# A change to a kernel

A Trainium2 kernel in Tile for eight cores. Each change is traced through the code before it is run; then its result is given, and at the end why.

## The inputs

From the reference program:

~~~python
kernel_name = 'mk_adj_preln_d4_adj_r2_61312c'
~~~

The reference program's inputs, by name, type and shape, before any split over the cores:

~~~text
x: bfloat16 [8, 1024, 256]
adj: bfloat16 [8, 1024, 1024]
nodemask: bfloat16 [8, 1024]
L0_gnn_Wqk: bfloat16 [256, 512]
L0_gnn_Wv: bfloat16 [256, 256]
L1_gnn_Wq: bfloat16 [256, 256]
L1_gnn_bq: bfloat16 [256]
L1_gnn_Wk: bfloat16 [256, 256]
L1_gnn_bk: bfloat16 [256]
L1_gnn_Wv: bfloat16 [256, 256]
L1_gnn_bv: bfloat16 [256]
L1_gnn_Wo: bfloat16 [256, 256]
L1_gnn_bo: bfloat16 [256]
L2_gnn_W1: bfloat16 [512, 256]
L2_gnn_b1: bfloat16 [512]
L2_gnn_gamma: bfloat16 [512]
L2_gnn_beta: bfloat16 [512]
L2_gnn_W2: bfloat16 [256, 512]
L2_gnn_b2: bfloat16 [256]
L3_gnn_Wq_w: bfloat16 [256, 256]
L3_gnn_Wq_b: bfloat16 [256]
L3_gnn_Wk_w: bfloat16 [256, 256]
L3_gnn_Wk_b: bfloat16 [256]
L3_gnn_Wv_w: bfloat16 [256, 256]
L3_gnn_Wv_b: bfloat16 [256]
~~~

## The kernel

This version passes the check below.

~~~python
from concourse import bass, mybir
from concourse.masks import make_identity
from concourse.replica_groups import get_cc_xor_peer_info
BF = mybir.dt.bfloat16
F32 = mybir.dt.float32
ALU = mybir.AluOpType
ACT = mybir.ActivationFunctionType
AX = mybir.AxisListType
ET = mybir.EngineType
N = 1024
D = 256
P = 128
T = N // P
H = 8
HD = D // H
L1_SCALE = 2.0 * HD ** -0.5
NEG = -3.0e38
EPS = 1e-5
LAG = 8
def input_shard_spec():
    b = ("core_a", "core_b", "hbm")
    return {"x": (b, None, None), "adj": (b, None, None), "nodemask": (b, None)}
def kernel(tc, ins, outs):
    nc = tc.nc
    with (
        tc.sbuf_pool(name="const", bufs=1) as cp,
        tc.sbuf_pool(name="work", bufs=3) as wp,
        tc.sbuf_pool(name="att", bufs=4) as ap_,
        tc.psum_pool(name="psS", bufs=2) as psS,
        tc.psum_pool(name="psB", bufs=4) as psB,
        tc.manual_schedule(engines={ET.PE, ET.Activation, ET.DVE, ET.Pool, ET.SP}),
    ):
        build(tc, nc, ins, outs[0], cp, wp, ap_, psS, psB)
def build(tc, nc, ins, out, cp, wp, ap_, psS, psB):
    x_in, adj_in, mask_in = ins["x"], ins["adj"], ins["nodemask"]
    V, S, G_, PE, SP = nc.vector, nc.scalar, nc.gpsimd, nc.tensor, nc.sync
    def ps_small(shape, dtype=F32):
        return psB.tile(shape, dtype, name="b")
    S.preload_act_table_set("natural_log_exp_and_others")
    xb = cp.tile([P, T, D], BF, name="xb", tag="t_xb_qT")
    xpm = cp.tile([P, T, D], BF, name="xpm", tag="t_xpm_h2")
    adjT = cp.tile([P, T, N], BF, name="adjT")
    adj = cp.tile([P, T, N], BF, name="adj", tag="t_adj_ev")
    wqkT = cp.tile([P, 4, D], BF, name="wqkT", tag="t_wqk_W1")
    w0 = cp.tile([P, 2, 2 * D], BF, name="w0", tag="t_w0_W2")
    adj_rows = adj_in[0].rearrange("(p t) k -> t p k", t=T)
    xb_src = x_in[0].rearrange("(t p) d -> p t d", p=P)
    SP.dma_start(out=xb[:, 0:4, :], in_=xb_src[:, 0:4, :])
    S.dma_start(out=w0[:, :, D:2 * D], in_=ins["L0_gnn_Wv"][:, :].rearrange("(a p) o -> p a o", p=P))
    S.dma_start(out=xb[:, 4:8, :], in_=xb_src[:, 4:8, :])
    mrow = cp.tile([T, P], BF, name="mrow")
    S.dma_start(out=mrow[:], in_=mask_in[0].rearrange("(r p) -> r p", p=P))
    for t in range(T):
        SP.dma_start_transpose(out=adjT[:, :, t * P:(t + 1) * P], in_=adj_rows[t])
        if t == 0:
            SP.dma_start_transpose(out=wqkT[:], in_=ins["L0_gnn_Wqk"][:, :])
    S.dma_start(out=xpm[:], in_=x_in[0].rearrange("(p t) d -> p t d", t=T))
    def wT(name, rows, cols, tag=None):
        t = cp.tile([P, cols // P, rows], BF, name=name + "T", tag=tag or name + "T")
        SP.dma_start_transpose(out=t[:], in_=ins[name][:, :])
        return t
    WkT = wT("L1_gnn_Wk", D, D)
    WqT = wT("L1_gnn_Wq", D, D)
    adj_pm = adj_in[0].rearrange("(p t) k -> p t k", t=T)
    SP.dma_start(out=adj[:, 0:2, :], in_=adj_pm[:, 0:2, :])
    WvT = wT("L1_gnn_Wv", D, D)
    SP.dma_start(out=adj[:, 2:8, :], in_=adj_pm[:, 2:8, :])
    WoT = wT("L1_gnn_Wo", D, D)
    V3T = wT("L3_gnn_Wv_w", D, D)
    epsc = cp.tile([P, 1], F32, name="epsc")
    G_.memset(epsc[:], EPS)
    neghalf = cp.tile([P, 1], F32, name="neghalf")
    G_.memset(neghalf[:], -0.5)
    ident = cp.tile([P, P], BF, name="ident")
    make_identity(nc, ident[:])
    mpm = cp.tile([P, T], BF, name="mpm")
    G_.dma_start(out=mpm[:], in_=mask_in[0].rearrange("(p t) -> p t", t=T))
    vec = cp.tile([22, P], BF, name="vec")
    r = 0
    for v, n in [
        (ins["L1_gnn_bq"], 2), (ins["L1_gnn_bk"], 2), (ins["L1_gnn_bv"], 2),
        (ins["L2_gnn_b1"], 4), (ins["L2_gnn_gamma"], 4), (ins["L2_gnn_beta"], 4),
        (ins["L3_gnn_Wq_b"], 2), (ins["L3_gnn_Wk_b"], 2),
    ]:
        src = v[0, :] if len(v.shape) == 2 else v[:]
        G_.dma_start(out=vec[r:r + n, :], in_=src.rearrange("(r p) -> r p", p=P))
        r += n
    mpmf = cp.tile([P, T], F32, name="mpmf")
    G_.tensor_copy(mpmf[:], mpm[:])
    identf = cp.tile([P, P], F32, name="identf")
    make_identity(nc, identf[:])
    ones_mat = cp.tile([P, P], F32, name="ones_mat")
    G_.memset(ones_mat[:], 1.0)
    mean_mat = cp.tile([P, P], BF, name="mean_mat")
    G_.memset(mean_mat[:], 1.0 / 512)
    hmask = cp.tile([P, 4], F32, name="hmask")
    G_.memset(hmask[:], 0.0)
    for j in range(4):
        G_.memset(hmask[32 * j:32 * j + 32, j:j + 1], 1.0)
    def bc_load(name):
        t = cp.tile([P, D], BF, name=name + "_bc")
        G_.dma_start(out=t[:], in_=ins[name][:].partition_broadcast(P))
        return t
    Wq3 = cp.tile([P, 2, D], BF, name="Wq3")
    Wk3 = cp.tile([P, 2, D], BF, name="Wk3")
    NQ = 4
    qTz = cp.tile([P, 4, 2, NQ * P], BF, name="qTz")
    def rstd(dst, var, scale=1.0):
        S.activation(dst, var, ACT.Ln, bias=epsc[:], scale=scale)
        S.activation(dst, dst, ACT.Exp, scale=-0.5)
    def tr_pair(xn, hT, t, slots, eng="s"):
        ps = ps_small([P, 2, 2 * P], BF)
        for k in range(2):
            for a in range(2):
                PE.transpose(ps[:, a, k * P:(k + 1) * P], xn[:, t + k, a * P:(a + 1) * P], ident[:])
        if not slots:
            if eng == "v":
                V.tensor_scalar_max(hT[:, :, t * P:(t + 2) * P], ps[:], 0.0)
            else:
                S.activation(hT[:, :, t * P:(t + 2) * P], ps[:], ACT.Relu)
            return
        for a in range(2):
            o = hT[:, a, :].rearrange("p (q t) -> p t q", t=T)[:, t:t + 2, :]
            i = ps[:, a, :].rearrange("p (t q) -> p t q", t=2)
            if eng == "v" or eng == "vs" and a == 0:
                V.tensor_copy(o, i)
            else:
                S.copy(o, i)
    def warm(n):
        ps = psS.tile([P, N], F32, name="s")
        for _ in range(n):
            PE.matmul(ps[:, 0:512], ident[:], xb[:, 0:2, :], start=True, stop=True)
    def stats_all(ts, src, mv):
        prev = None
        for t in ts:
            st = wp.tile([P, 6], F32, name="bnst", bufs=6)
            V.bn_stats(st[:], src(t))
            if prev is not None:
                V.bn_aggr(mv[:, prev[0], :], prev[1][:])
            prev = (t, st)
        V.bn_aggr(mv[:, prev[0], :], prev[1][:])
    def neg_mean(eng, nm, mv, rs, ts):
        if eng is V:
            V.scalar_tensor_tensor(nm[:, ts], mv[:, ts, 0], -1.0, rs[:, ts], ALU.mult, ALU.mult)
            return
        for t in range(ts.start, ts.stop):
            eng.tensor_scalar(nm[:, t:t + 1], mv[:, t, 0:1], rs[:, t:t + 1], -1.0, ALU.mult, ALU.mult)
    def relu_ln(dst, src, rs, nm, t):
        S.activation(dst, src, ACT.Relu, bias=nm[:, t:t + 1], scale=rs[:, t:t + 1])
    mv0 = cp.tile([P, T, 2], F32, name="mv0")
    rs0 = cp.tile([P, T], F32, name="rs0")
    xn0 = cp.tile([P, T, D], BF, name="xn0", tag="t_xn")
    hm = cp.tile([P, T, D], BF, name="hm", tag="t_hm_z2")
    h0T = cp.tile([P, 2, N], BF, name="h0T", tag="t_hT")
    nm0 = cp.tile([P, T], F32, name="nm0")
    maskT = cp.tile([P, T], F32, name="maskT")
    def hm0(eng, t):
        eng.tensor_scalar(hm[:, t, :], xn0[:, t, :], 0.0, maskT[:, t:t + 1], ALU.max, ALU.mult)
    stats_all(range(0, 4), lambda t: xb[:, t, :], mv0)
    rstd(rs0[:, 0:4], mv0[:, 0:4, 1])
    mps = ps_small([P, T], BF)
    PE.transpose(mps[:], mrow[:], ident[0:T, 0:T])
    stats_all(range(4, 6), lambda t: xb[:, t, :], mv0)
    V.tensor_copy(maskT[:], mps[:])
    neg_mean(V, nm0, mv0, rs0, slice(0, 4))
    stats_all(range(6, 8), lambda t: xb[:, t, :], mv0)
    for t in range(2):
        relu_ln(xn0[:, t, :], xb[:, t, :], rs0, nm0, t)
    rstd(rs0[:, 4:8], mv0[:, 4:8, 1])
    for t in range(2, 4):
        relu_ln(xn0[:, t, :], xb[:, t, :], rs0, nm0, t)
    hm0(V, 0)
    hm0(V, 1)
    for t in range(4, T):
        V.tensor_scalar(
            xn0[:, t, :], xb[:, t, :], mv0[:, t, 0:1], rs0[:, t:t + 1], ALU.subtract, ALU.mult
        )
        if t > 4:
            hm0(V, t - 1)
    hm0(V, 7)
    for t in range(2, 4):
        hm0(V, t)
    G_.memset(qTz[:], 0.0)
    bo_bc, b2_bc, bv3_bc = bc_load("L1_gnn_bo"), bc_load("L2_gnn_b2"), bc_load("L3_gnn_Wv_b")
    for w, n in ((Wq3, "L3_gnn_Wq_w"), (Wk3, "L3_gnn_Wk_w")):
        G_.dma_start(out=w[:], in_=ins[n][:, :].rearrange("(a p) d -> p a d", p=P))
    warm(8)
    tr_pair(xn0, h0T, 0, False)
    warm(2)
    tr_pair(xn0, h0T, 2, False)
    for a in range(2):
        ps = ps_small([P, D])
        for tb in range(2):
            PE.matmul(
                ps[:], wqkT[:, tb, a * P:(a + 1) * P], wqkT[:, 2 + tb, :], start=tb == 0, stop=tb == 1
            )
        S.copy(w0[:, a, 0:D], ps[:])
    tr_pair(xn0, h0T, 4, False)
    warm(1)
    tr_pair(xn0, h0T, 6, False, "v")
    HT = cp.tile([P, T, N], BF, name="HT", tag="t_HT_wt3")
    HB = cp.tile([P, T, N], BF, name="HB", tag="t_HB_rr")
    x = cp.tile([P, T, D], F32, name="x")
    wl = cp.tile([P, T], F32, name="wl")
    be = cp.tile([P, T], F32, name="be")
    h0T_s = h0T[:].rearrange("p a (q t) -> p a t q", t=T)
    qts = {}
    def q_mm(t):
        ps = ps_small([P, D])
        for a in range(2):
            PE.matmul(ps[:], h0T_s[:, a, t, :], w0[:, a, 0:D], start=a == 0, stop=a == 1)
        qts[t] = wp.tile([P, D], F32, name="qt", tag="qt", bufs=3)
        S.activation(qts[t][:], ps[:], ACT.Copy, scale=mpmf[:, t:t + 1])
    v0 = {}
    def hb(eng, *es):
        for e in es:
            if eng is S:
                S.activation(HB[:, e, :], HT[:, e, :], ACT.Copy, scale=be[:, e:e + 1])
            else:
                eng.tensor_scalar_mul(HB[:, e, :], HT[:, e, :], be[:, e:e + 1])
    def v_mm(*ts):
        for t in ts:
            if t % 4 == 0:
                v0[t // 4] = psS.tile([P, 4, D], F32, name="s")
            for a in range(2):
                PE.matmul(v0[t // 4][:, t % 4, :], h0T_s[:, a, t, :], w0[:, a, D:2 * D], start=a == 0, stop=a == 1)
    for t in range(T):
        ps = ps_small([P, D])[:] if t % 2 else psS.tile([P, N], F32, name="s")[:, 0:D]
        for j in range(T):
            PE.matmul(ps, adjT[:, j, t * P:(t + 1) * P], hm[:, j, :], start=j == 0, stop=j == T - 1)
        if t == 0:
            q_mm(0)
        if t == 2:
            vps = ps_small([P, 22], BF)
            PE.transpose(vps[:], vec[:], ident[0:22, 0:22])
            vT = cp.tile([P, 22], F32, name="vT")
            S.copy(vT[:], vps[:])
        if t + 1 < T:
            q_mm(t + 1)
        junk = wp.tile([P, D], BF, name="junk", bufs=2)
        V.tensor_tensor_reduce(
            out=junk[:], in0=ps, in1=qts[t][:], scale=1.0 / 16, scalar=0.0,
            op0=ALU.mult, op1=ALU.add, accum_out=wl[:, t:t + 1],
        )
        for e in ((0, 1), (2, 3), (4,), (5,), (6,), (7,), (), ())[t]:
            V.tensor_scalar(
                HT[:, e, :], adjT[:, e, :], 0.0, 0.0, ALU.not_equal, ALU.add, accum_out=be[:, e:e + 1]
            )
        if t in (1, 5):
            b4 = be[:, t - 1:t + 3]
            V.tensor_scalar_max(b4, b4, 1.0)
            V.reciprocal(b4, b4)
        if t == 1:
            hb(G_, 0, 1)
        if t == 2:
            hb(S, 2)
        if t == 3:
            hb(S, 3)
        if t == 6:
            hb(S, 6)
            hb(V, 4, 5)
    bqT, bkT, bvT = vT[:, 0:2], vT[:, 2:4], vT[:, 4:6]
    b1T, gamT, betT = vT[:, 6:10], vT[:, 10:14], vT[:, 14:18]
    b3qT = vT[:, 18:20]
    b3b = cp.tile([P, 2], BF, name="b3b")
    G_.tensor_copy(b3b[:], b3qT)
    v_mm(0, 1, 2, 3)
    wmx = cp.tile([P, 1], F32, name="wmx")
    V.reduce_max(wmx[:], wl[:], axis=AX.X)
    hb(V, 7)
    psm = ps_small([P, P])
    PE.matmul(psm[:], wmx[:].to_broadcast([P, P]), identf[:], start=True, stop=True)
    v_mm(4, 5, 6, 7)
    ngm = cp.tile([P, 1], F32, name="ngm")
    V.tensor_reduce(ngm[:], psm[:], axis=AX.X, op=ALU.max, negate=True)
    we = cp.tile([P, T], F32, name="we")
    wes = cp.tile([P, 1], F32, name="wes")
    S.activation(we[:], wl[:], ACT.Exp, bias=ngm[:], scale=1.0, accum_out=wes[:])
    psz = ps_small([P, 1])
    PE.matmul(psz[:], ones_mat[:], wes[:], start=True, stop=True)
    sm = cp.tile([P, T], F32, name="sm")
    rz0 = cp.tile([P, 1], F32, name="rz0")
    V.reciprocal(rz0[:], psz[:])
    V.tensor_scalar_mul(sm[:], we[:], rz0[:])
    Gm = cp.tile([P, T, N], BF, name="Gm")
    def g_work():
        for m in range(T):
            c0 = m * P
            while c0 < N:
                w = min(512, N - c0)
                ps = ps_small([P, w])
                for e in range(T):
                    PE.matmul(
                        ps[:], HT[:, e, m * P:(m + 1) * P], HB[:, e, c0:c0 + w], start=e == 0, stop=e == T - 1
                    )
                    if e == T - 1:
                        S.copy(Gm[:, m, c0:c0 + w], ps[:])
                        c0 += w
                        if c0 == N and m < T - 1:
                            SP.dma_start_transpose(
                                out=Gm[:, m + 1:T, m * P:(m + 1) * P], in_=Gm[:, m, (m + 1) * P:N]
                            )
                    yield
                yield
    gw = g_work()
    hn1 = cp.tile([P, T, D], BF, name="hn1", tag="t_xn")
    h1T = cp.tile([P, 2, N], BF, name="h1T", tag="t_hT")
    mv1 = cp.tile([P, T, 2], F32, name="mv1")
    rs1 = cp.tile([P, T], F32, name="rs1")
    nm1 = cp.tile([P, T], F32, name="nm1")
    kT = cp.tile([P, 2, N], BF, name="kT", tag="t_kT")
    qT = cp.tile([P, 2, N], BF, name="qT", tag="t_xb_qT")
    def nat(dst, m, half):
        return dst[:, m, :].rearrange("p (q t) -> p t q", t=T)[:, 4 * half:4 * half + 4, :]
    def proj(W, hT, m, half):
        ps = ps_small([P, 512])
        for a in range(2):
            PE.matmul(
                ps[:].rearrange("p (t q) -> p t q", t=4), W[:, a, m * P:(m + 1) * P], nat(hT, a, half),
                start=a == 0, stop=a == 1,
            )
        return ps
    def k_proj(W, bias, dst, hT, m, half, eng):
        ps = proj(W, hT, m, half)[:].rearrange("p (t q) -> p t q", t=4)
        if eng == "v":
            V.tensor_scalar_add(nat(dst, m, half), ps, bias[:, m:m + 1])
        else:
            S.activation(nat(dst, m, half), ps, ACT.Identity, bias=bias[:, m:m + 1])
    def q_proj(W, bias, dst, hT, m, half, eng):
        ps = proj(W, hT, m, half)
        o = dst[:, m, half * 512:(half + 1) * 512]
        if eng == "v":
            V.tensor_scalar_add(o, ps[:], bias[:, m:m + 1])
        else:
            S.activation(o, ps[:], ACT.Identity, bias=bias[:, m:m + 1])
    def q_strips(j, t, n):
        js = slice(32 * j, 32 * j + 32)
        b = (t % NQ) * P
        G_.dma_start(out=qTz[js, j, :, b:b + n * P], in_=qT[js, :, t * P:(t + n) * P])
    def q_mask(h):
        V.tensor_scalar_mul(qTz[:, h % 4, h // 4, 0:P], qT[:, h // 4, 0:P], hmask[:, h % 4:h % 4 + 1])
    sts = {}
    def s_mm(u):
        t, h = u // H, u % H
        sts[u] = psS.tile([P, N], F32, name="s")
        for half in range(2):
            hs = slice(half * 512, (half + 1) * 512)
            PE.matmul(sts[u][:, hs], qTz[:, h % 4, h // 4, (t % NQ) * P:(t % NQ + 1) * P], kT[:, h // 4, hs], start=True, stop=True)
    bst = {}
    def ln1_add(*ts):
        for k in ts:
            V.scalar_tensor_tensor(
                x[:, k, :], v0[k // 4][:, k % 4, :], sm[:, k:k + 1], xpm[:, k, :], ALU.mult, ALU.add
            )
    def ln1_add_pool(k):
        S.activation(x[:, k, :], v0[k // 4][:, k % 4, :], ACT.Copy, scale=sm[:, k:k + 1])
        G_.tensor_add(x[:, k, :], x[:, k, :], xpm[:, k, :])
    def ln1_hv(*ks):
        for k in ks:
            V.tensor_scalar(hn1[:, k, :], x[:, k, :], mv1[:, k, 0:1], rs1[:, k:k + 1], ALU.subtract, ALU.mult)
        for k in ks:
            V.tensor_scalar_max(hn1[:, k, :], hn1[:, k, :], 0.0)
    def ln1_bn(t):
        for k in (t, t + 1):
            bst[k] = wp.tile([P, 6], F32, name="bnst", bufs=6)
            V.bn_stats(bst[k][:], x[:, k, :])
    def ln1_ag(t):
        for k in (t, t + 1):
            V.bn_aggr(mv1[:, k, :], bst[k][:])
        rstd(rs1[:, t:t + 2], mv1[:, t:t + 2, 1])
    def ln1_h(t):
        neg_mean(G_, nm1, mv1, rs1, slice(t, t + 2))
        for k in (t, t + 1):
            relu_ln(hn1[:, k, :], x[:, k, :], rs1, nm1, k)
    def g_fill(n):
        for _ in range(n):
            next(gw)
    dnc = cp.tile([P, T], F32, name="dnc")
    dnr = cp.tile([P, N], F32, name="dnr")
    dn_ps = []
    def dn_part(t):
        if t == 0:
            dn_ps.append(ps_small([P, T]))
        for e in range(T):
            PE.matmul(
                dn_ps[0][:, t:t + 1], HT[:, e, t * P:(t + 1) * P], adjT[:, e, 0:1], start=e == 0, stop=e == T - 1
            )
    dnw = cp.tile([P, 2, T], F32, name="dnw")
    def dn_col():
        V.tensor_single_scalar(dnw[:, 1, :], dnw[:, 0, :], 0.0, ALU.is_gt)
        V.tensor_scalar_max(dnc[:], dnw[:, 0, :], 1e-37)
        V.reciprocal(dnc[:], dnc[:])
        G_.tensor_mul(dnc[:], dnc[:], dnw[:, 1, :])
    def dn_row(n):
        ps = ps_small([P, 2 * P])
        for k in range(2):
            t = n * 2 + k
            PE.matmul(
                ps[:, k * P:(k + 1) * P], dnc[:, t:t + 1].to_broadcast([P, P]), identf[:], start=True, stop=True
            )
        S.copy(dnr[:, n * 256:(n + 1) * 256], ps[:])
    M3 = cp.tile([P, 2, D], BF, name="M3")
    b3T = cp.tile([P, 2], F32, name="b3T")
    def l3_fold():
        ps = ps_small([P, 2, D])
        for m in range(2):
            for o in range(2):
                PE.matmul(ps[:, m, :], Wq3[:, o, m * P:(m + 1) * P], Wk3[:, o, :], start=o == 0, stop=o == 1)
        S.copy(M3[:], ps[:])
        ps = ps_small([P, 2])
        for m in range(2):
            for o in range(2):
                PE.matmul(
                    ps[:, m:m + 1], Wk3[:, o, m * P:(m + 1) * P], b3b[:, o:o + 1], start=o == 0, stop=o == 1
                )
        S.copy(b3T[:], ps[:])
    ln1_add_pool(6)
    ln1_add_pool(7)
    g_fill(9)
    for t in range(T):
        dn_part(t)
    ln1_add(0, 1)
    ln1_bn(0)
    ln1_add(2)
    ln1_ag(0)
    ln1_add(3)
    ln1_bn(2)
    ln1_h(0)
    ln1_add(4)
    ln1_ag(2)
    ln1_add(5)
    ln1_bn(4)
    S.copy(dnw[:, 0, :], dn_ps[0][:])
    tr_pair(hn1, h1T, 0, True)
    g_fill(7)
    neg_mean(G_, nm1, mv1, rs1, slice(2, 4))
    ln1_ag(4)
    relu_ln(hn1[:, 2, :], x[:, 2, :], rs1, nm1, 2)
    ln1_bn(6)
    v1 = cp.tile([P, T, H, HD + 1], BF, name="v1", tag="t_v")
    G_.memset(v1[:, :, :, HD:HD + 1], 1.0)
    def v_proj(kt2, eng):
        ps = ps_small([P, 2, D])
        for k in range(2):
            for a in range(2):
                PE.matmul(
                    ps[:, k, :], h1T[:, a, (2 * kt2 + k) * P:(2 * kt2 + k + 1) * P], WvT[:, a, :], start=a == 0, stop=a == 1
                )
        o, i = v1[:, 2 * kt2:2 * kt2 + 2, :, 0:HD], ps[:].rearrange("p k (h d) -> p k h d", h=H)
        if eng == "v":
            V.tensor_copy(o, i)
        else:
            S.copy(o, i)
    ln1_ag(6)
    relu_ln(hn1[:, 3, :], x[:, 3, :], rs1, nm1, 3)
    tr_pair(hn1, h1T, 2, True)
    ln1_hv(4, 5)
    ln1_hv(6, 7)
    tr_pair(hn1, h1T, 4, True)
    g_fill(2)
    tr_pair(hn1, h1T, 6, True, "v")
    k_proj(WkT, bkT, kT, h1T, 0, 0, "s")
    q_proj(WqT, bqT, qT, h1T, 0, 0, "v")
    warm(2)
    k_proj(WkT, bkT, kT, h1T, 0, 1, "s")
    for h in range(4):
        q_mask(h)
    v_proj(0, "v")
    dn_col()
    s_mm(0)
    s_mm(1)
    q_proj(WqT, bqT, qT, h1T, 1, 0, "s")
    k_proj(WkT, bkT, kT, h1T, 1, 0, "s")
    k_proj(WkT, bkT, kT, h1T, 1, 1, "s")
    c1 = cp.tile([P, D], F32, name="c1")
    def make_c1():
        bvb = cp.tile([P, 2, P], BF, name="bvb")
        G_.tensor_copy(bvb[:], bvT.unsqueeze(2).to_broadcast([P, 2, P]))
        ps = ps_small([P, D])
        for a in range(2):
            PE.matmul(ps[:], bvb[:, a, :], WoT[:, a, :], start=a == 0, stop=a == 1)
        S.copy(c1[:], ps[:])
        G_.tensor_add(c1[:], c1[:], bo_bc[:])
    W1T = wT("L2_gnn_W1", 2 * D, D, "t_wqk_W1")
    W2T = wT("L2_gnn_W2", D, 2 * D, "t_w0_W2")
    W2c = cp.tile([P, 4, D + 1], BF, name="W2c")
    wt = cp.tile([P, 2, D], F32, name="wt")
    def w2_fold():
        gb = cp.tile([P, 2, 4, P], BF, name="gb", tag="t_hm_z2")
        gamb, betb = gb[:, 0], gb[:, 1]
        G_.tensor_copy(betb, betT.unsqueeze(2).to_broadcast([P, 4, P]))
        yield
        G_.tensor_scalar_mul(gamb, gamT.unsqueeze(2).to_broadcast([P, 4, P]), 1.0 / 512)
        G_.memset(W2c[:, :, D:D + 1], 1.0 / 512)
        yield
        ps = ps_small([P, 2, D])
        for hb_ in range(4):
            PE.matmul(ps[:, 0, :], gamb[:, hb_, :], W2T[:, hb_, :], start=hb_ == 0, stop=hb_ == 3)
        yield
        for hb_ in range(4):
            PE.matmul(ps[:, 1, :], betb[:, hb_, :], W2T[:, hb_, :], start=hb_ == 0, stop=hb_ == 3)
        S.copy(wt[:], ps[:])
        yield
        for hb_ in range(4):
            w2g = wp.tile([P, D], F32, name="w2g", tag="qt", bufs=3)
            G_.tensor_scalar_mul(w2g[:], W2T[:, hb_, :], gamT[:, hb_:hb_ + 1])
            G_.tensor_sub(W2c[:, hb_, 0:D], w2g[:], wt[:, 0, :])
            yield
    h2 = cp.tile([P, T, D], BF, name="h2", tag="t_xpm_h2")
    mv2 = cp.tile([P, T, 2], F32, name="mv2")
    rs2 = cp.tile([P, T, 2], F32, name="rs2")
    pts, ptTs, pvs, tmp = {}, {}, {}, {}
    def unit(u):
        t = u // H
        prod = ap_.tile([P, N], F32, name="prod")
        mx = wp.tile([P, 2], F32, name="mx", bufs=6)
        V.tensor_tensor_reduce(
            out=prod[:], in0=sts[u][:], in1=adj[:, t, :], scale=L1_SCALE, scalar=NEG,
            op0=ALU.mult, op1=ALU.max, accum_out=mx[:, 0:1],
        )
        G_.tensor_scalar_mul(mx[:, 1:2], mx[:, 0:1], -1.0)
        if u % 2 == 0:
            pts[u // 2] = ap_.tile([P, 2, N], BF, name="pt", bufs=3)
        pt = pts[u // 2]
        S.activation(pt[:, u % 2, :], prod[:], ACT.Exp, bias=mx[:, 1:2], scale=1.0)
        if u % 2 and u < NU - 1:
            ptT = ap_.tile([P, 16, P], BF, name="ptT", bufs=4)
            ptTs[u // 2] = ptT
            SP.dma_start_transpose(out=ptT[:], in_=pt[:].rearrange("p a k -> p (a k)"))
    def pv_unit(u):
        t, h = u // H, u % H
        if h == 0:
            pvs[t] = ps_small([P, H, HD + 1])
        ptT = ptTs[u // 2]
        for kb in range(T):
            PE.matmul(
                pvs[t][:, h, :], ptT[:, (u % 2) * T + kb, :], v1[:, kb, h, :], start=kb == 0, stop=kb == T - 1
            )
    def late(t):
        return t >= T - 3
    def fin_a(t):
        rz = wp.tile([P, H], F32, name="rz")
        V.reciprocal(rz[:], pvs[t][:, :, HD])
        ctx = wp.tile([P, D], BF, name="ctx")
        V.tensor_tensor(
            ctx[:].rearrange("p (h d) -> p h d", h=H), pvs[t][:, :, 0:HD],
            rz[:].unsqueeze(2).to_broadcast([P, H, HD]), op=ALU.mult,
        )
        tmp[t] = ctx
    def fin_b(t):
        ctx = tmp[t]
        cps = ps_small([P, 2, P], BF)
        for a in range(2):
            PE.transpose(cps[:, a, :], ctx[:, a * P:(a + 1) * P], ident[:])
        ctxT = wp.tile([P, 2, P], BF, name="ctxT")
        S.copy(ctxT[:], cps[:])
        tmp[t] = ctxT
    def fin_c(t):
        ctxT = tmp[t]
        ops = ps_small([P, D])
        for a in range(2):
            PE.matmul(ops[:], ctxT[:, a, :], WoT[:, a, :], start=a == 0, stop=a == 1)
        tmp[t] = ops
    def fin_c2(t):
        V.tensor_tensor(x[:, t, :], tmp[t][:], x[:, t, :], op=ALU.add)
    def fin_d(t):
        st = wp.tile([P, 6], F32, name="bnst", bufs=6)
        V.bn_stats(st[:], x[:, t, :])
        tmp[t] = st
    def fin_e(t):
        V.bn_aggr(mv2[:, t, :], tmp[t][:])
        r0 = rs2[:, t, 0:1]
        if late(t):
            rstd(r0, mv2[:, t, 1:2])
        else:
            G_.tensor_scalar_add(r0, mv2[:, t, 1:2], EPS)
            G_.tensor_tensor(r0, r0, neghalf[:], op=ALU.pow)
    def fin_f(t):
        def half(k):
            c = slice(k * P, (k + 1) * P)
            G_.tensor_scalar(h2[:, t, c], x[:, t, c], mv2[:, t, 0:1], r0, ALU.subtract, ALU.mult)
            G_.tensor_scalar_max(h2[:, t, c], h2[:, t, c], 0.0)
        r0 = rs2[:, t, 0:1]
        if late(t):
            xc = wp.tile([P, D], F32, name="xc", tag="qt", bufs=3)
            V.tensor_scalar(xc[:], x[:, t, :], mv2[:, t, 0:1], 0.0, ALU.subtract, ALU.max)
            V.tensor_scalar_mul(h2[:, t, :], xc[:], r0)
        else:
            half(0)
            at(now[0] + 1, half, 1)
    def fin_g(t):
        G_.tensor_add(x[:, t, :], x[:, t, :], h2[:, t, :])
    def fin_h(t):
        G_.tensor_add(x[:, t, :], x[:, t, :], b2_bc[:])
    NU = T * H
    jobs = {}
    def at(u, fn, *args):
        jobs.setdefault(u, []).append((fn, args))
    def chain(u, gen, step):
        def run():
            if next(gen, "done") != "done":
                at(now[0] + step, run)
        at(u, run)
    now = [0]
    for n, u in enumerate((1, 3, 5)):
        at(u, v_proj, n + 1, "s")
    at(50, l3_fold)
    for h in range(4, 8):
        at(1, q_mask, h)
    for j in range(4):
        at(0, q_strips, j, 1, 1)
        at(3 + j, q_strips, j, 2, 2)
        at(23 + 2 * j, q_strips, j, 4, 2)
        at(33 + j, q_strips, j, 6, 2)
    for t in range(T):
        at(17 + t, lambda t=t: G_.tensor_add(x[:, t, :], x[:, t, :], c1[:]))
    at(15, make_c1)
    for n in range(4):
        at(28 + 2 * n, dn_row, n)
    chain(38, w2_fold(), 2)
    busy = {17, 20, 28, 30, 32, 34, 42, 44}
    for u in range(NU):
        for _ in range(0 if u in busy or u < 10 else 3 if u % 3 == 0 else 2):
            at(u, lambda: next(gw, None))
    for t in range(T - 1):
        last = t * H + 7 + LAG
        for fn, d in (
            (fin_a, 1), (fin_b, 3), (fin_c, 6), (fin_c2, 7), (fin_d, 8), (fin_e, 9), (fin_f, 10), (fin_g, 12), (fin_h, 13)
        ):
            if last + d < NU:
                at(last + d, fn, t)
    at(17, q_proj, WqT, bqT, qT, h1T, 0, 1, "s")
    at(20, q_proj, WqT, bqT, qT, h1T, 1, 1, "s")
    oP = {}
    pieces = [(0, 0, j) for j in range(5)]
    pieces += [(0, 1, j) for j in range(5)] + [(1, hf, j) for j in range(5) for hf in range(2)]
    pieces += [(dd, hf, j) for j in range(5, T) for hf in range(2) for dd in range(2)]
    def conv1(n):
        for _ in range(n):
            dd, hf, j = pieces.pop(0)
            if (dd, hf) not in oP:
                if (dd, hf) == (0, 0):
                    oP[0, 0] = ps_small([P, 512])[:]
                else:
                    st = psS.tile([P, N], F32, name="s")
                    for k in ((0, 1),) if dd == 0 else ((1, 0), (1, 1)):
                        oP[k] = st[:, k[1] * 512:(k[1] + 1) * 512]
            PE.matmul(
                oP[dd, hf], h2[:, j, dd * P:(dd + 1) * P], Gm[:, j, hf * 512:(hf + 1) * 512],
                start=j == 0, stop=j == T - 1,
            )
    for u in range(NU):
        now[0] = u
        unit(u)
        if 1 <= u < NU - 1:
            s_mm(u + 1)
        if u >= LAG:
            pv_unit(u - LAG)
        done = 0
        while done < len(jobs.get(u, [])):
            fn, args = jobs[u][done]
            fn(*args)
            done += 1
        if u == 55:
            for _ in gw:
                pass
        if u >= 59:
            conv1(1)
    ptL = ap_.tile([P, 16, P], BF, name="ptT", bufs=4)
    ptTs[NU // 2 - 1] = ptL
    def pe_tr(u):
        ps = ps_small([P, T, P], BF)
        k = u % 2
        for kb in range(T):
            PE.transpose(ps[:, kb, :], pts[u // 2][:, k, kb * P:(kb + 1) * P], ident[:])
        V.tensor_copy(ptL[:, 8 * k:8 * k + 8, :], ps[:])
    a, b, c = T - 3, T - 2, T - 1
    fin_e(a)
    fin_a(b)
    pe_tr(NU - 2)
    fin_f(a)
    conv1(5)
    pv_unit(NU - 8)
    pv_unit(NU - 7)
    fin_b(b)
    conv1(5)
    pe_tr(NU - 1)
    pv_unit(NU - 6)
    pv_unit(NU - 5)
    fin_c(b)
    fin_c2(b)
    fin_d(b)
    conv1(4)
    pv_unit(NU - 4)
    pv_unit(NU - 3)
    pv_unit(NU - 2)
    fin_e(b)
    pv_unit(NU - 1)
    fin_f(b)
    fin_g(a)
    fin_h(a)
    fin_g(b)
    fin_h(b)
    fin_a(c)
    conv1(3)
    fin_b(c)
    conv1(2)
    fin_c(c)
    fin_c2(c)
    fin_d(c)
    fin_e(c)
    conv1(4)
    fin_f(c)
    conv1(len(pieces))
    fin_g(c)
    fin_h(c)
    oT = cp.tile([P, 2, N], BF, name="oT", tag="t_xb_qT")
    rr = cp.tile([P, 8, N], BF, name="rr", tag="t_HB_rr")
    z2 = cp.tile([P, T, D], BF, name="z2", tag="t_hm_z2")
    sv = cp.tile([P, T, 2], F32, name="sv")
    sr = cp.tile([P, T], F32, name="sr")
    for half in range(2):
        hs = slice(half * 512, (half + 1) * 512)
        for dd in range(2):
            V.tensor_mul(oT[:, dd, hs], oP[dd, half], dnr[:, hs])
    def w1_mm(m, half):
        hs = slice(half * 512, (half + 1) * 512)
        ps = ps_small([P, 512])
        for a in range(2):
            PE.matmul(ps[:], W1T[:, a, m * P:(m + 1) * P], oT[:, a, hs], start=a == 0, stop=a == 1)
        if m == 2:
            V.tensor_scalar(rr[:, m, hs], ps[:], b1T[:, m:m + 1], 0.0, ALU.add, ALU.max)
        else:
            S.activation(rr[:, m, hs], ps[:], ACT.Relu, bias=b1T[:, m:m + 1])
        (G_ if m == 0 else V).tensor_mul(rr[:, 4 + m, hs], rr[:, m, hs], rr[:, m, hs])
    def z_pair(t, ps):
        for k in range(2):
            ts_ = slice((t + k) * P, (t + k + 1) * P)
            for hb_ in range(4):
                PE.matmul(ps[k][:, 0:D + 1], rr[:, hb_, ts_], W2c[:, hb_, :], start=hb_ == 0, stop=hb_ == 3)
        for k in range(2):
            ts_ = slice((t + k) * P, (t + k + 1) * P)
            for n, hb_ in enumerate((1, 2, 3, 0)):
                PE.matmul(
                    ps[k][:, D + 1:D + 2], rr[:, 4 + hb_, ts_], mean_mat[:, 0:1], start=n == 0, stop=n == 3
                )
        for k in range(2):
            V.tensor_copy(sv[:, t + k, :], ps[k][:, D:D + 2])
    def z_norm(t, ps):
        nv = wp.tile([P, 2], F32, name="nv")
        V.tensor_mul(nv[:], sv[:, t:t + 2, 0], sv[:, t:t + 2, 0])
        for k in range(2):
            V.tensor_scalar(sv[:, t + k, 1:2], sv[:, t + k, 1:2], nv[:, k:k + 1], 0.0, ALU.subtract, ALU.max)
        rstd(sr[:, t:t + 2], sv[:, t:t + 2, 1])
        for k in range(2):
            V.scalar_tensor_tensor(z2[:, t + k, :], ps[k][:, 0:D], sr[:, t + k:t + k + 1], wt[:, 1, :], ALU.mult, ALU.add)
    def warm_b(n):
        ps = ps_small([P, 512])
        for _ in range(n):
            PE.matmul(ps[:], ident[:], Gm[:, 0, 0:512], start=True, stop=True)
    for m in range(4):
        w1_mm(m, 0)
    for m in range(4):
        w1_mm(m, 1)
    zps = {}
    for g in range(4):
        if g == 2:
            zps[g] = [ps_small([P, D + 2])[:] for _ in range(2)]
        else:
            st = psS.tile([P, 2, 512], F32, name="s")
            zps[g] = [st[:, k, :] for k in range(2)]
        z_pair(2 * g, zps[g])
        if g:
            z_norm(2 * g - 2, zps[g - 1])
    z_norm(6, zps[3])
    warm_b(6)
    hn3 = cp.tile([P, T, D], BF, name="hn3", tag="t_xn")
    h3T = cp.tile([P, 2, N], BF, name="h3T", tag="t_hT")
    mv3 = cp.tile([P, T, 2], F32, name="mv3")
    rs3 = cp.tile([P, T], F32, name="rs3")
    nm3 = cp.tile([P, T], F32, name="nm3")
    st3 = {}
    def conv2(t):
        ps = ps_small([P, D])
        for j in range(T):
            PE.matmul(ps[:], Gm[:, j, t * P:(t + 1) * P], z2[:, j, :], start=j == 0, stop=j == T - 1)
        V.scalar_tensor_tensor(x[:, t, :], ps[:], dnc[:, t:t + 1], x[:, t, :], ALU.mult, ALU.add)
        st3[t] = wp.tile([P, 6], F32, name="bnst", bufs=6)
        V.bn_stats(st3[t][:], x[:, t, :])
    def ln3_pair(t):
        for k in (t, t + 1):
            V.bn_aggr(mv3[:, k, :], st3[k][:])
        rstd(rs3[:, t:t + 2], mv3[:, t:t + 2, 1])
        if t == T - 2:
            xc = [wp.tile([P, D], F32, name="xc", tag="qt", bufs=3) for _ in range(2)]
            for k in range(2):
                V.tensor_scalar(xc[k][:], x[:, t + k, :], mv3[:, t + k, 0:1], 0.0, ALU.subtract, ALU.max)
            for k in range(2):
                V.tensor_scalar_mul(hn3[:, t + k, :], xc[k][:], rs3[:, t + k:t + k + 1])
            return
        neg_mean(G_, nm3, mv3, rs3, slice(t, t + 2))
        for k in (t, t + 1):
            relu_ln(hn3[:, k, :], x[:, k, :], rs3, nm3, k)
    q3 = cp.tile([P, 2, N], BF, name="q3", tag="t_xb_qT")
    v3 = cp.tile([P, T, D + 1], BF, name="v3", tag="t_v")
    G_.memset(v3[:, :, D:D + 1], 1.0)
    for t in range(T):
        conv2(t)
        if t % 2:
            ln3_pair(t - 1)
        if t in (4, 6):
            tr_pair(hn3, h3T, t - 4, True, "v" if t == 6 else "s")
    tr_pair(hn3, h3T, 4, True, "v")
    for m in range(2):
        q_proj(M3, b3T, q3, h3T, m, 0, "v")
    tr_pair(hn3, h3T, 6, True, "vs")
    for t in range(T):
        G_.tensor_add(x[:, t, :], x[:, t, :], bv3_bc[:])
    wt3 = cp.tile([P, T, N], BF, name="wt3", tag="t_HT_wt3")
    def scores3(half, kp):
        hs = slice(half * 512, (half + 1) * 512)
        st = psS.tile([P, 2, 512], F32, name="s")
        for kk in range(2):
            kt = kp * 2 + kk
            for a in range(2):
                PE.matmul(st[:, kk, :], h3T[:, a, kt * P:(kt + 1) * P], q3[:, a, hs], start=a == 0, stop=a == 1)
        ex = wp.tile([P, 2, 512], BF, name="ex", tag="ex", bufs=2)
        S.activation(ex[:], st[:], ACT.Exp)
        V.tensor_mul(wt3[:, kp * 2:kp * 2 + 2, hs], ex[:], adjT[:, kp * 2:kp * 2 + 2, hs])
    def v3_proj(kt):
        ps = ps_small([P, D])
        for a in range(2):
            PE.matmul(ps[:], h3T[:, a, kt * P:(kt + 1) * P], V3T[:, a, :], start=a == 0, stop=a == 1)
        V.tensor_copy(v3[:, kt, 0:D], ps[:])
    evA = cp.tile([P, 2, 8, 512], BF, name="evA", tag="t_HB_rr")
    evB = cp.tile([P, 2, 8, 512], BF, name="evB", tag="t_adj_ev")
    ev = [evA[:, 0], evA[:, 1], evB[:, 0], evB[:, 1]]
    oq = cp.tile([P, 4, 2 * D], BF, name="oq", tag="t_xpm_h2")
    out_v = out[:, :, :].rearrange("b (p t) d -> p b t d", t=T)
    with tc.collective(replica_groups=[list(range(8))], shared_outs=[evA[:], evB[:]], sems=4) as cc:
        def pv3(t):
            ps = ps_small([P, D + 1])
            for kt in range(T):
                PE.matmul(ps[:], wt3[:, kt, t * P:(t + 1) * P], v3[:, kt, :], start=kt == 0, stop=kt == T - 1)
            rz = wp.tile([P, 1], F32, name="rz3")
            V.reciprocal(rz[:], ps[:, D:D + 1])
            q = t // 2
            V.scalar_tensor_tensor(
                oq[:, q, (t % 2) * D:(t % 2) * D + D], ps[:, 0:D], rz[:], x[:, t, :], ALU.mult, ALU.add
            )
            if t % 2:
                send(q)
        def send(q):
            for arm in tc.SwitchCoreId([ET.Pool, ET.SP], n=128):
                r = arm.logical % 8
                if r == 0:
                    if q == 0:
                        cc.wait_entry_barrier(synchronizes=[ev[q]])
                    SP.dma_start(
                        out=out_v[:, 0, 2 * q:2 * q + 2, :], in_=oq[:, q, :].rearrange("p (t d) -> p t d", t=2)
                    )
                else:
                    to = get_cc_xor_peer_info(arm.logical, r)
                    cc.remote_dma(
                        ev[q][:, r, :], oq[:, q, :], remote_sem=cc.sems[q], pid=to.peer_pid,
                        routing_id=to.peer_routing_id, dma_engine_mask=to.peer_dma_mask,
                    )
        def store(q):
            for arm in tc.SwitchCoreId([ET.Pool, ET.SP], n=128):
                if arm.logical % 8 == 0:
                    n = sum(
                        bin(get_cc_xor_peer_info(arm.logical + r, r).peer_dma_mask).count("1") for r in range(1, 8)
                    )
                    cc.wait_inc(cc.sems[q], n, acquire=[ev[q]])
                    for bs in (slice(1, 4), slice(4, 8)):
                        SP.dma_start(
                            out=out_v[:, bs, 2 * q:2 * q + 2, :],
                            in_=ev[q][:, bs, :].rearrange("p b (t d) -> p b t d", t=2),
                        )
        scores3(0, 0)
        for m in range(2):
            q_proj(M3, b3T, q3, h3T, m, 1, "v")
        scores3(0, 1)
        v3_proj(0)
        v3_proj(1)
        scores3(0, 2)
        v3_proj(2)
        v3_proj(3)
        scores3(0, 3)
        v3_proj(4)
        v3_proj(5)
        scores3(1, 0)
        v3_proj(6)
        v3_proj(7)
        pv3(0)
        pv3(1)
        scores3(1, 1)
        store(0)
        pv3(2)
        pv3(3)
        store(1)
        scores3(1, 2)
        scores3(1, 3)
        pv3(4)
        pv3(5)
        pv3(6)
        pv3(7)
        store(2)
        store(3)
~~~

## The check

Each version is built for the chip and then run in the instruction-level simulator with its race detector on. The run must end, and the outputs must be finite and agree with the reference within bounds. A version can fail by a data race, a semaphore race, a deadlock, NaN or inf, wrong values, a read of memory that it has not written, or a refusal by the build. The simulator fills memory that was never written with NaN and refuses most reads of bytes that still belong to an earlier tile. Tile gives a tile its slot at its first write; tiles of one tag take their slots in the order in which the code first writes them, while other ready work may be reordered; a deadlock over slots is found when the kernel is built.

## Change 1, to the kernel above

~~~diff
--- before.py
+++ after.py
@@ -283,26 +283,23 @@
     V.reciprocal(rz0[:], psz[:])
     V.tensor_scalar_mul(sm[:], we[:], rz0[:])
     Gm = cp.tile([P, T, N], BF, name="Gm")
-    def g_work():
-        for m in range(T):
-            c0 = m * P
-            while c0 < N:
-                w = min(512, N - c0)
-                ps = ps_small([P, w])
-                for e in range(T):
-                    PE.matmul(
-                        ps[:], HT[:, e, m * P:(m + 1) * P], HB[:, e, c0:c0 + w], start=e == 0, stop=e == T - 1
-                    )
-                    if e == T - 1:
-                        S.copy(Gm[:, m, c0:c0 + w], ps[:])
-                        c0 += w
-                        if c0 == N and m < T - 1:
-                            SP.dma_start_transpose(
-                                out=Gm[:, m + 1:T, m * P:(m + 1) * P], in_=Gm[:, m, (m + 1) * P:N]
-                            )
-                    yield
-                yield
-    gw = g_work()
+    left = [N - m * P for m in range(T)]
+    def g_bank(*parts):
+        ps = ps_small([P, 512])
+        o = 0
+        for m, c0, w in parts:
+            for e in range(T):
+                PE.matmul(
+                    ps[:, o:o + w], HT[:, e, m * P:(m + 1) * P], HB[:, e, c0:c0 + w], start=e == 0, stop=e == T - 1
+                )
+                if e < T - 1:
+                    yield w / 2048
+            S.copy(Gm[:, m, c0:c0 + w], ps[:, o:o + w])
+            left[m] -= w
+            if left[m] == 0 and m < T - 1:
+                SP.dma_start_transpose(out=Gm[:, m + 1:T, m * P:(m + 1) * P], in_=Gm[:, m, (m + 1) * P:N])
+            o += w
+            yield w / 2048
     hn1 = cp.tile([P, T, D], BF, name="hn1", tag="t_xn")
     h1T = cp.tile([P, 2, N], BF, name="h1T", tag="t_hT")
     mv1 = cp.tile([P, T, 2], F32, name="mv1")
@@ -372,9 +369,6 @@
         neg_mean(G_, nm1, mv1, rs1, slice(t, t + 2))
         for k in (t, t + 1):
             relu_ln(hn1[:, k, :], x[:, k, :], rs1, nm1, k)
-    def g_fill(n):
-        for _ in range(n):
-            next(gw)
     dnc = cp.tile([P, T], F32, name="dnc")
     dnr = cp.tile([P, N], F32, name="dnr")
     dn_ps = []
@@ -391,14 +385,16 @@
         V.tensor_scalar_max(dnc[:], dnw[:, 0, :], 1e-37)
         V.reciprocal(dnc[:], dnc[:])
         G_.tensor_mul(dnc[:], dnc[:], dnw[:, 1, :])
-    def dn_row(n):
-        ps = ps_small([P, 2 * P])
-        for k in range(2):
-            t = n * 2 + k
+    def dn_row(half):
+        ps = ps_small([P, 512])
+        for k in range(4):
+            t = half * 4 + k
             PE.matmul(
                 ps[:, k * P:(k + 1) * P], dnc[:, t:t + 1].to_broadcast([P, P]), identf[:], start=True, stop=True
             )
-        S.copy(dnr[:, n * 256:(n + 1) * 256], ps[:])
+            if k == 3:
+                S.copy(dnr[:, half * 512:(half + 1) * 512], ps[:])
+            yield 0.26
     M3 = cp.tile([P, 2, D], BF, name="M3")
     b3T = cp.tile([P, 2], F32, name="b3T")
     def l3_fold():
@@ -406,17 +402,16 @@
         for m in range(2):
             for o in range(2):
                 PE.matmul(ps[:, m, :], Wq3[:, o, m * P:(m + 1) * P], Wk3[:, o, :], start=o == 0, stop=o == 1)
-        S.copy(M3[:], ps[:])
-        ps = ps_small([P, 2])
-        for m in range(2):
-            for o in range(2):
-                PE.matmul(
-                    ps[:, m:m + 1], Wk3[:, o, m * P:(m + 1) * P], b3b[:, o:o + 1], start=o == 0, stop=o == 1
-                )
-        S.copy(b3T[:], ps[:])
+            if m:
+                S.copy(M3[:], ps[:])
+            yield 0.26
+    def q_late(m):
+        q_proj(WqT, bqT, qT, h1T, m, 1, "s")
+        yield 0.5
     ln1_add_pool(6)
     ln1_add_pool(7)
-    g_fill(9)
+    for _ in g_bank((0, 0, 512)):
+        pass
     for t in range(T):
         dn_part(t)
     ln1_add(0, 1)
@@ -432,7 +427,9 @@
     ln1_bn(4)
     S.copy(dnw[:, 0, :], dn_ps[0][:])
     tr_pair(hn1, h1T, 0, True)
-    g_fill(7)
+    g1 = g_bank((0, 512, 512))
+    for _ in range(6):
+        next(g1)
     neg_mean(G_, nm1, mv1, rs1, slice(2, 4))
     ln1_ag(4)
     relu_ln(hn1[:, 2, :], x[:, 2, :], rs1, nm1, 2)
@@ -457,7 +454,8 @@
     ln1_hv(4, 5)
     ln1_hv(6, 7)
     tr_pair(hn1, h1T, 4, True)
-    g_fill(2)
+    for _ in g1:
+        pass
     tr_pair(hn1, h1T, 6, True, "v")
     k_proj(WkT, bkT, kT, h1T, 0, 0, "s")
     q_proj(WqT, bqT, qT, h1T, 0, 0, "v")
@@ -473,43 +471,48 @@
     k_proj(WkT, bkT, kT, h1T, 1, 0, "s")
     k_proj(WkT, bkT, kT, h1T, 1, 1, "s")
     c1 = cp.tile([P, D], F32, name="c1")
+    bvb = cp.tile([P, 2, P], BF, name="bvb")
+    G_.tensor_copy(bvb[:], bvT.unsqueeze(2).to_broadcast([P, 2, P]))
     def make_c1():
-        bvb = cp.tile([P, 2, P], BF, name="bvb")
-        G_.tensor_copy(bvb[:], bvT.unsqueeze(2).to_broadcast([P, 2, P]))
-        ps = ps_small([P, D])
+        ps = ps_small([P, D + 2])
         for a in range(2):
-            PE.matmul(ps[:], bvb[:, a, :], WoT[:, a, :], start=a == 0, stop=a == 1)
-        S.copy(c1[:], ps[:])
+            PE.matmul(ps[:, 0:D], bvb[:, a, :], WoT[:, a, :], start=a == 0, stop=a == 1)
+        for m in range(2):
+            for o in range(2):
+                PE.matmul(
+                    ps[:, D + m:D + m + 1], Wk3[:, o, m * P:(m + 1) * P], b3b[:, o:o + 1], start=o == 0, stop=o == 1
+                )
+        S.copy(c1[:], ps[:, 0:D])
+        S.copy(b3T[:], ps[:, D:D + 2])
         G_.tensor_add(c1[:], c1[:], bo_bc[:])
+        yield 0.5
     W1T = wT("L2_gnn_W1", 2 * D, D, "t_wqk_W1")
     W2T = wT("L2_gnn_W2", D, 2 * D, "t_w0_W2")
     W2c = cp.tile([P, 4, D + 1], BF, name="W2c")
     wt = cp.tile([P, 2, D], F32, name="wt")
+    gb = cp.tile([P, 2, 4, P], BF, name="gb", tag="t_hm_z2")
+    gamb, betb = gb[:, 0], gb[:, 1]
+    G_.tensor_copy(betb, betT.unsqueeze(2).to_broadcast([P, 4, P]))
+    G_.tensor_scalar_mul(gamb, gamT.unsqueeze(2).to_broadcast([P, 4, P]), 1.0 / 512)
+    G_.memset(W2c[:, :, D:D + 1], 1.0 / 512)
+    def w2_col(hb_):
+        w2g = wp.tile([P, D], F32, name="w2g", tag="qt", bufs=3)
+        G_.tensor_scalar_mul(w2g[:], W2T[:, hb_, :], gamT[:, hb_:hb_ + 1])
+        G_.tensor_sub(W2c[:, hb_, 0:D], w2g[:], wt[:, 0, :])
     def w2_fold():
-        gb = cp.tile([P, 2, 4, P], BF, name="gb", tag="t_hm_z2")
-        gamb, betb = gb[:, 0], gb[:, 1]
-        G_.tensor_copy(betb, betT.unsqueeze(2).to_broadcast([P, 4, P]))
-        yield
-        G_.tensor_scalar_mul(gamb, gamT.unsqueeze(2).to_broadcast([P, 4, P]), 1.0 / 512)
-        G_.memset(W2c[:, :, D:D + 1], 1.0 / 512)
-        yield
         ps = ps_small([P, 2, D])
-        for hb_ in range(4):
-            PE.matmul(ps[:, 0, :], gamb[:, hb_, :], W2T[:, hb_, :], start=hb_ == 0, stop=hb_ == 3)
-        yield
-        for hb_ in range(4):
-            PE.matmul(ps[:, 1, :], betb[:, hb_, :], W2T[:, hb_, :], start=hb_ == 0, stop=hb_ == 3)
-        S.copy(wt[:], ps[:])
-        yield
-        for hb_ in range(4):
-            w2g = wp.tile([P, D], F32, name="w2g", tag="qt", bufs=3)
-            G_.tensor_scalar_mul(w2g[:], W2T[:, hb_, :], gamT[:, hb_:hb_ + 1])
-            G_.tensor_sub(W2c[:, hb_, 0:D], w2g[:], wt[:, 0, :])
-            yield
+        for k, l in ((0, gamb), (1, betb)):
+            for hb_ in range(4):
+                PE.matmul(ps[:, k, :], l[:, hb_, :], W2T[:, hb_, :], start=hb_ == 0, stop=hb_ == 3)
+            if k:
+                S.copy(wt[:], ps[:])
+                for hb_ in range(4):
+                    at(now[0] + 5 + 2 * hb_, w2_col, hb_)
+            yield 0.52
     h2 = cp.tile([P, T, D], BF, name="h2", tag="t_xpm_h2")
     mv2 = cp.tile([P, T, 2], F32, name="mv2")
     rs2 = cp.tile([P, T, 2], F32, name="rs2")
-    pts, ptTs, pvs, tmp = {}, {}, {}, {}
+    pts, ptTs, pvs, pbank, tmp = {}, {}, {}, {}, {}
     def unit(u):
         t = u // H
         prod = ap_.tile([P, N], F32, name="prod")
@@ -530,11 +533,12 @@
     def pv_unit(u):
         t, h = u // H, u % H
         if h == 0:
-            pvs[t] = ps_small([P, H, HD + 1])
+            pbank[t] = ps_small([P, 512])
+            pvs[t] = pbank[t][:, 0:H * (HD + 1)].rearrange("p (h d) -> p h d", h=H)
         ptT = ptTs[u // 2]
         for kb in range(T):
             PE.matmul(
-                pvs[t][:, h, :], ptT[:, (u % 2) * T + kb, :], v1[:, kb, h, :], start=kb == 0, stop=kb == T - 1
+                pvs[t][:, h], ptT[:, (u % 2) * T + kb, :], v1[:, kb, h, :], start=kb == 0, stop=kb == T - 1
             )
     def late(t):
         return t >= T - 3
@@ -549,20 +553,20 @@
         tmp[t] = ctx
     def fin_b(t):
         ctx = tmp[t]
-        cps = ps_small([P, 2, P], BF)
+        cps = pbank[t][:, 384:512].bitcast(BF).rearrange("p (a q) -> p a q", a=2)
         for a in range(2):
             PE.transpose(cps[:, a, :], ctx[:, a * P:(a + 1) * P], ident[:])
         ctxT = wp.tile([P, 2, P], BF, name="ctxT")
-        S.copy(ctxT[:], cps[:])
+        S.copy(ctxT[:], cps)
         tmp[t] = ctxT
     def fin_c(t):
         ctxT = tmp[t]
-        ops = ps_small([P, D])
+        ops = pbank[t][:, 0:D]
         for a in range(2):
-            PE.matmul(ops[:], ctxT[:, a, :], WoT[:, a, :], start=a == 0, stop=a == 1)
+            PE.matmul(ops, ctxT[:, a, :], WoT[:, a, :], start=a == 0, stop=a == 1)
         tmp[t] = ops
     def fin_c2(t):
-        V.tensor_tensor(x[:, t, :], tmp[t][:], x[:, t, :], op=ALU.add)
+        V.tensor_tensor(x[:, t, :], tmp[t], x[:, t, :], op=ALU.add)
     def fin_d(t):
         st = wp.tile([P, 6], F32, name="bnst", bufs=6)
         V.bn_stats(st[:], x[:, t, :])
@@ -596,15 +600,27 @@
     jobs = {}
     def at(u, fn, *args):
         jobs.setdefault(u, []).append((fn, args))
-    def chain(u, gen, step):
-        def run():
-            if next(gen, "done") != "done":
-                at(now[0] + step, run)
-        at(u, run)
+    fills = [make_c1(), q_late(0), q_late(1), g_bank((1, 128, 512))]
+    fills += [g_bank((1, 640, 384), (3, 896, 128)), dn_row(0), g_bank((2, 256, 512)), dn_row(1)]
+    fills += [g_bank((2, 768, 256), (6, 768, 256)), w2_fold(), g_bank((3, 384, 512)), g_bank((4, 512, 512))]
+    fills += [g_bank((5, 640, 384), (7, 896, 128)), l3_fold()]
+    ended = [-9, -9]
+    cur = []
+    def fill(u, budget):
+        while budget > 0:
+            if not cur:
+                if not fills or u < ended[-2] + 4:
+                    return
+                cur.append(fills.pop(0))
+            c = next(cur[0], None)
+            if c is None:
+                ended.append(u)
+                cur.clear()
+            else:
+                budget -= c
     now = [0]
-    for n, u in enumerate((1, 3, 5)):
-        at(u, v_proj, n + 1, "s")
-    at(50, l3_fold)
+    for n in range(3):
+        at(n, v_proj, n + 1, "s")
     for h in range(4, 8):
         at(1, q_mask, h)
     for j in range(4):
@@ -614,14 +630,8 @@
         at(33 + j, q_strips, j, 6, 2)
     for t in range(T):
         at(17 + t, lambda t=t: G_.tensor_add(x[:, t, :], x[:, t, :], c1[:]))
-    at(15, make_c1)
-    for n in range(4):
-        at(28 + 2 * n, dn_row, n)
-    chain(38, w2_fold(), 2)
-    busy = {17, 20, 28, 30, 32, 34, 42, 44}
-    for u in range(NU):
-        for _ in range(0 if u in busy or u < 10 else 3 if u % 3 == 0 else 2):
-            at(u, lambda: next(gw, None))
+    for u in range(9, NU):
+        at(u, fill, u, 0.52)
     for t in range(T - 1):
         last = t * H + 7 + LAG
         for fn, d in (
@@ -629,8 +639,6 @@
         ):
             if last + d < NU:
                 at(last + d, fn, t)
-    at(17, q_proj, WqT, bqT, qT, h1T, 0, 1, "s")
-    at(20, q_proj, WqT, bqT, qT, h1T, 1, 1, "s")
     oP = {}
     pieces = [(0, 0, j) for j in range(5)]
     pieces += [(0, 1, j) for j in range(5)] + [(1, hf, j) for j in range(5) for hf in range(2)]
@@ -661,11 +669,9 @@
             fn, args = jobs[u][done]
             fn(*args)
             done += 1
-        if u == 55:
-            for _ in gw:
-                pass
         if u >= 59:
             conv1(1)
+    assert not fills and not cur
     ptL = ap_.tile([P, 16, P], BF, name="ptT", bufs=4)
     ptTs[NU // 2 - 1] = ptL
     def pe_tr(u):
~~~

### Trace

1. Hunks in order.
 - `g_work` becomes `g_bank(*parts)`, with a `left` counter per row block. It touches one `psB` bank, `HT`, `HB`, `Gm` and the SP transposes.
 - `dn_row` goes from four calls of 256 columns to two generators of 512.
 - `l3_fold` loses its bias part and `q_late` is new.
 - `g_fill(9)`, `g_fill(7)`, `g_fill(2)` become runs over two banks.
 - `bvb` and `gb` (tag `t_hm_z2`) are written earlier, and `make_c1` also makes `b3T`.
 - `w2_fold` schedules `w2_col` through `at`.
 - `pbank[t]` holds P·V, the context transpose (through `bitcast`) and the projection.
 - `fills`/`fill` replace `chain`, `busy`, the `gw` drains and the two late `q_proj` jobs. `v_proj` moves to units 0, 1, 2.

2. Is all of the upper triangle of `Gm` computed?
 - m=0: 0-512 and 512-1024, before the units.
 - m=1: (128,512) and (640,384). m=2: (256,512) and (768,256). m=3: (896,128) and (384,512).
 - m=4: (512,512). m=5: (640,384). m=6: (768,256). m=7: (896,128).
 - `left` starts at 1024, 896, 768, 640, 512, 384, 256, 128, and the parts sum to exactly those.
 - For m=3 the 128-wide part comes first, leaving 512. The transpose is issued only after the (384,512) copy, so its source columns 512-1024 are written.
 - Widths per bank are 512, 512, 512, 512, 512, 512, 512, 512, so `o` never passes one bank.

3. Two parts share a bank: does the second `start` spoil the first? The PSUM page of the Trainium skill says `first_mm` clears bits and not data, over the whole bank. The first part has ended its accumulation, and its columns are not written again. ACT reads part one while PE would write part two in the same bank; both are accesses to one tile, and Tile serialises two engines on one bank of a tensor. In `make_c1`, the three groups (D, D+0, D+1) run one after another, so no open group is cleared.

4. Do the early partial runs add up? `g_bank((0, 0, 512))` yields eight times and is exhausted. `g1` makes 6 matmuls, then `for _ in g1` makes 2 more, the copy and the transpose. During the gap `g1` holds one bank and each `tr_pair` takes another, with four available.

5. Does every fill finish, and in time? Trip by trip, with budget 0.52 and gate `ended[-2] + 4`:
 - u=9: `make_c1` yields 0.5, 0.02 is left, it ends (9), and `q_late(0)` is issued.
 - u=10: `q_late(0)` ends, then the gate 9+4 holds. u=13: `q_late(1)` is issued and ends.
 - u=14-16: g(1,128), with 3, 3, 2 matmuls. u=17-20: the 384+128 bank, then one step of `dn_row(0)`, which ends at 22.
 - u=24-26: g(2,256), then `dn_row(1)`, ending at 28.
 - u=30-33: the 256+256 bank, 5, 5, 5, 1. `w2_fold` steps at 33 and 34 and ends at 35.
 - u=37-39: g(3,384). u=39-42: g(4,512). u=43-46: the (5),(7) bank. `l3_fold` at 46 and 47.
 
 At u=47 `fills` and `cur` are empty, so the assert after the loop holds.

6. Consumers against those times.
 - `c1` is written at 9; the adds begin at 17.
 - `qT`'s second half is written by 13; `q_strips(j, 4, 2)` begins at 23.
 - `w2_col` is queued from `now[0]` = 34 at 39, 41, 43, 45, all inside the 64 units, so every column block of `W2c` is written. `wt` is copied in program order before them. The last column of `W2c` is set earlier by `G_.memset`.
 - `dnc` is final in `dn_col`, before unit 0. `dnr` is complete at 28.
 - `Gm` is complete at 46, and `conv1` begins at 59. `M3` and `b3T` are read only in the tail.
 - v1 blocks are written by unit 2, and the first `pv_unit` is at unit 8.

7. `at` is called inside `w2_fold`, above `def at`. Is the name bound? The generator body starts only at u=33, after `at` and `now` exist. Appends go to later units, and the job loop rechecks `len` anyway.

8. Do long-lived `pbank` tiles starve the four slots?
 - `pbank[t]` is first written at 8t+8 and last read by `fin_c2` at 8t+22.
 - `pbank[t+1]` starts at 8t+16, and `pbank[t+2]` at 8t+24, after the release. So at most two are live, plus one fill: three.
 - In the kernel before the change, strict rotation over four slots would already stall at `oP[0, 0]`, which outlives many later banks there; release order is by tile, so a live count is the measure.
 - At u=59: `pbank[5]` (to 62), `pbank[6]`, `oP[0, 0]`. Three.
 - Tail: `pbank[6]`, `oP[0, 0]` and the bank of `pe_tr(NU - 2)`; then `pbank[7]` joins, and `pe_tr(NU - 1)` makes four. `fin_b`/`fin_c` for t=6 now need no new bank. `pe_tr`'s copy on DVE follows directly and frees its slot.
 
 No instruction waits on one issued later in its own queue.

9. Is the shared `pbank` layout sound?
 - P·V takes 8*33 = 264 fp32 columns. The transpose takes columns 384-512, that is 256 bf16, viewed as [P, 2, 128]. The projection takes 0-256.
 - 264 < 384, so there is no overlap with the transpose. The projection overwrites P·V only after `fin_a` has read it on DVE (units last+1 and last+6); the tile's own dependency orders that.
 - The Trainium skill's PSUM page warns that a 2-byte transpose writes pairs of slots and clears the bank's bits. Runs of 128, unit step, 4-byte start: each element lands in place. All P·V groups of that t ended at `last`, so no sum is broken. `fin_c` starts with `start=a == 0`.
 - Output and input of the transpose are both bf16. `bitcast` appears nowhere else in the printed code; its definition is not shown.

10. Early `gb`: slot `t_hm_z2` belonged to `hm`, last read in the layer-0 matmuls, which come earlier in every queue. `z2` comes after `gb`'s matmuls. `bvT`, `betT`, `gamT` come from `vT`, written at t=2 of that loop. Space grows by nothing, since the same tiles exist.

11. SP and ACT order: a `Gm` transpose waits on ACT copies that wait on PE matmuls of the same unit. Those need only `HT`, `HB` and a free bank, and `pv_unit(u - LAG)` needs a transpose issued several units before. No cycle appears.

12. Weighing: no fault was found in coverage, deadlines or slots. The riskiest new access is the transpose into `pbank[t][:, 384:512].bitcast(BF)`. It is closed by the 264-column P·V extent and by the order `fin_a`, `fin_b`, `fin_c`. What remains is a build refusal of that view or an unforeseen slot stall. The forecast is a pass.

Verdict before the run: it passes the check (chance of passing: 86 in 100).

### Result

The version passed the check.

## Why change 1 passed

A near version read memory that it had not written, or went out of bounds:

~~~text
concourse.bass_interp.WorkerFailure: Worker process crashed during simulation: 1 (exit code 1), 2 (exit code 1), 3 (exit code 1), 4 (exit code 1), 5 (exit code 1), 6 (exit code 1), 7 (exit code 1), 8 (exit code 1)
Worker 1 raised RuntimeError: Attempt to read data for sbuf tensor Gm_487 (id: 78) accessed memory that's partially uninitialized
(The other workers' errors are in this exception's `raised`, and on stderr.)
~~~

From that version to this one:

~~~diff
--- before.py
+++ after.py
@@ -284,4 +284,5 @@
     V.tensor_scalar_mul(sm[:], we[:], rz0[:])
     Gm = cp.tile([P, T, N], BF, name="Gm")
+    left = [N - m * P for m in range(T)]
     def g_bank(*parts):
         ps = ps_small([P, 512])
@@ -295,5 +296,6 @@
                     yield w / 2048
             S.copy(Gm[:, m, c0:c0 + w], ps[:, o:o + w])
-            if c0 + w == N and m < T - 1:
+            left[m] -= w
+            if left[m] == 0 and m < T - 1:
                 SP.dma_start_transpose(out=Gm[:, m + 1:T, m * P:(m + 1) * P], in_=Gm[:, m, (m + 1) * P:N])
             o += w
~~~

The easiest place to break is the mirror transpose of a row block of `Gm`. It reads `in_=Gm[:, m, (m + 1) * P:N]`, so every column right of the diagonal block must already be copied out of PSUM.

The old `g_work` walked `c0` upward through each row, so the part that reached `N` was always the last. The new `fills` list breaks that for one row. `g_bank((1, 640, 384), (3, 896, 128))` runs well before `g_bank((3, 384, 512))`: the first copies row 3 at unit 20, the second at unit 39. Every other row still takes its parts in ascending order.

With the test `c0 + w == N`, the 128-wide part of row 3 fires the transpose at once. It then reads columns 512 to 1024 while 512 to 896 are unwritten. That fits the message, which reports `Gm_487` as "partially uninitialized". It names no instruction, but the two versions differ only in this test, and row 3 is the only row for which the old and the new test fire at different parts.

`left[m] -= w` counts columns instead: row 3 goes 640, 512, 0, and the transpose waits for the 512-wide copy. The deciding rule, that the read of a `dma_start_transpose` must touch only written bytes, comes from the message and the check; the order comes from the code.

On a chip. No chip run of this version is shown, and a pass in the simulator leaves that open.

The trace in hindsight. The forecast was right. Step 2 decided it: it saw that row 3's 128-wide part comes first, leaving 512, and that the transpose follows the (384,512) copy.

One count there is false. "Widths per bank are 512, 512, 512, 512, 512, 512, 512, 512" lists eight; the row widths sum to 4608, which is nine banks of 512. The conclusion is unharmed. The unit-by-unit schedule of step 5 recounts correctly. Step 11's "PE matmuls of the same unit" is not exact: by that schedule the matmuls of one bank spread over several units, and row 3's transpose at unit 39 also reads the copy of unit 20. Those are all issued earlier, so no cycle follows.

Step 8 took slot release per tile as an inference from the passing kernel, and step 9 left the `bitcast` view open because its definition is not printed. The pass settles both for the build and simulator. Step 12 ranked the `bitcast` view as riskiest, although the near version failed at the access closed in step 2.

To carry over. When work on a row is repacked into out-of-order parts, check whether a follow-up that reads the whole row fires on reaching the row's end or on all its columns being done, and walk the one row whose parts are reversed.
